# A change to a kernel

A Trainium2 kernel in Tile for eight cores. Each change is traced through the code before it is run; then its result is given, and at the end why.

## The inputs

From the reference program:

~~~python
kernel_name = 'mk_adaln_d1_jaxref_r8_90efab'
~~~

The reference program's inputs, by name, type and shape, before any split over the cores:

~~~text
L0_attn_x: bfloat16 [4, 1024, 128]
L0_attn_conv_w: bfloat16 [128, 1, 4]
L0_attn_conv_b: bfloat16 [128]
L0_attn_x_proj_dt_w: bfloat16 [64, 128]
L0_attn_dt_proj_w: bfloat16 [128, 64]
L0_attn_dt_proj_b: bfloat16 [128]
L0_attn_B_proj_w: bfloat16 [16, 128]
L0_attn_C_proj_w: bfloat16 [16, 128]
L0_attn_A_log: bfloat16 [128, 16]
L0_attn_D_param: bfloat16 [128]
L0_ffn_gate_w: bfloat16 [8, 128]
L0_ffn_gate_b: bfloat16 [8]
L0_ffn_w1: bfloat16 [8, 128, 176]
L0_ffn_b1: bfloat16 [8, 176]
L0_ffn_w3: bfloat16 [8, 128, 176]
L0_ffn_b3: bfloat16 [8, 176]
L0_ffn_w2: bfloat16 [8, 176, 128]
L0_ffn_b2: bfloat16 [8, 128]
L0_ffn_sw1: bfloat16 [128, 176]
L0_ffn_sb1: bfloat16 [176]
L0_ffn_sw3: bfloat16 [128, 176]
L0_ffn_sb3: bfloat16 [176]
L0_ffn_sw2: bfloat16 [176, 128]
L0_ffn_sb2: bfloat16 [128]
L0_c: bfloat16 [4, 128]
L0_wmod: bfloat16 [128, 768]
~~~

## The kernel

This version passes the check below.

~~~python
import ml_dtypes
import numpy as np
import concourse.bass as bass
import concourse.tile as tile
from concourse import mybir
from concourse.libnrt import (
    PhysicalAddress,
    get_dma_mask_from_physical,
    logical_to_physical_core_id,
)
F32 = mybir.dt.float32
F32R = mybir.dt.float32r
I32 = mybir.dt.int32
BF16 = mybir.dt.bfloat16
ACT = mybir.ActivationFunctionType
ALU = mybir.AluOpType
AX = mybir.AxisListType
POOL = mybir.EngineType.Pool
P = 128
NT = 4
T = 512
G = 16
E = 8
HP = 192
BP = {3, 5, 7, 9, 11, 13, 15}
CP = {0, 1, 2, 4, 5, 6, 8, 9, 10, 12, 13, 14}
GD = {7, 10}
MP = {3, 4, 5, 7, 8, 9}
QR = 16
def input_shard_spec():
    return {
        "L0_attn_x": (("core_a", "core_b"), None, None),
        "L0_c": (("core_a", "core_b"), None),
    }
def _constants():
    ident = np.eye(P)
    sel = np.broadcast_to(np.array([0.0, 1.0]), (P, 2))
    spread = np.zeros((P, P))
    for e in range(E):
        spread[e, e * QR : (e + 1) * QR] = 1.0
    return np.concatenate([ident, sel, spread], axis=1).astype(ml_dtypes.bfloat16)
def _route(arm, rank):
    src = int(arm) % 128
    lg = arm.logical - arm.logical % 8 + rank
    dst = logical_to_physical_core_id(lg, arm.node_id_4, trn_type="TRN2")
    pa = PhysicalAddress.from_phys(dst, node_id=arm.node_id_4)
    return pa, get_dma_mask_from_physical(src, dst)
def kernel(tc, ins, outs):
    nc = tc.nc
    I = {k.replace("L0_attn_", "a_").replace("L0_ffn_", "f_").replace("L0_", ""): v[tuple(slice(None) for _ in v.shape)] for k, v in ins.items()}
    out = outs[0]
    const_d = nc.inline_tensor(_constants(), name="const_tab")
    with (
        tc.sbuf_pool(name="const", bufs=1) as cp,
        tc.sbuf_pool(name="work", bufs=1) as wp,
        tc.sbuf_pool(name="scan", bufs=8) as sp,
        tc.psum_pool(name="psum", bufs=6) as pp,
        tc.psum_pool(name="psum_y", bufs=1) as py,
    ):
        E_ = mybir.EngineType
        half = nc.vector.snap(nc.vector.partition_id() % 2)
        carry = [cp.tile([P, 1], BF16, name=f"carry{q}") for q in range(G)]
        gather = [cp.tile([P, 8, 256], BF16, name=f"gather{k}") for k in range(2)]
        warm = cp.tile([P, T], BF16, name="warm")
        xh = cp.tile([P, P], BF16, name="xh")
        early = cp.tile([P, 1], BF16, name="early")
        with tc.manual_schedule(engines={E_.PE, E_.Activation, E_.DVE, E_.Pool}):
            nc.vector.memset(warm[:], 0.0)
            nc.vector.tensor_copy(early[:], warm[:, bass.ds(half, 1)])
            nc.vector.memset(xh[:], 1.0)
        for cq in carry:
            nc.vector.memset(cq[:], 0.0)
        for g in gather:
            nc.gpsimd.memset(g[:], 0.0)
        with tc.collective(
            replica_groups=[list(range(8))],
            shared_outs=[*(cq[:] for cq in carry), *(g[:] for g in gather)],
            sems=G + 4,
        ) as cc:
            for arm in tc.SwitchCoreId([POOL]):
                me = arm.logical % 8
                cc.wait_entry_barrier(synchronizes=[*(g[:] for g in gather), *(cq[:] for cq in carry)])
                if me % 2:
                    n = bin(_route(arm, me - 1)[1]).count("1")
                    for q in range(G):
                        cc.wait_inc(cc.sems[q], n, acquire=[carry[q][:]])
            with tc.manual_schedule(engines={E_.PE, E_.Activation, E_.DVE, E_.Pool}):
                _body(tc, nc, I, const_d, cp, wp, sp, pp, py, carry, gather, warm, xh, half, out, cc)
def _body(tc, nc, I, const_d, cp, wp, sp, pp, py, carry, gather, warm, xh, half, out, cc):
    V, S, GP, PE, SY = nc.vector, nc.scalar, nc.gpsimd, nc.tensor, nc.sync
    def ps(shape, dt=F32):
        return pp.tile(shape, dt, name="ps", tag="ps")
    def ct(shape, dt, name):
        return cp.tile(shape, dt, name=name)
    x = I["a_x"]
    const = ct([P, 258], BF16, "const")
    x_sb = ct([P, 2 * T], BF16, "x_sb")
    colb = ct([P, 4], BF16, "colb")
    rows = ct([40, P], BF16, "rows")
    wmod = ct([P, 6 * P], BF16, "wmod")
    convw = ct([P, 4], BF16, "convw")
    wx = ct([64, P], BF16, "wx")
    wdt = ct([P, 64], BF16, "wdt")
    alog = ct([P, 16], BF16, "alog")
    eps = ct([P, 1], F32, "eps")
    V.memset(eps[:], 1e-5)
    def warm_up(k, d=None):
        d = ps([P, T]) if d is None else d
        for _ in range(k):
            PE.matmul(d[:], warm[:, 0:P], warm[:], start=True, stop=True)
    d0 = ps([P, T])
    warm_up(9, d0)
    S.preload_act_table_set("natural_log_exp_and_others")
    S.dma_start(out=colb[:, 0:1], in_=I["c"][0, :].unsqueeze(1))
    S.dma_start(out=xh[0:3, :], in_=x[0, 509:512, :])
    S.dma_start(out=const[:], in_=const_d[:, :])
    SY.dma_start(
        out=x_sb[:].rearrange("p (s f) -> p s f", s=2),
        in_=x[0, :, :].rearrange("(s p j) d -> p s (j d)", s=2, j=NT),
    )
    SY.dma_start(out=wmod[:], in_=I["wmod"][:, :])
    SY.dma_start(out=alog[:], in_=I["a_A_log"][:, :])
    SY.dma_start(out=convw[:], in_=I["a_conv_w"][:, 0, :])
    SY.dma_start(out=colb[:, 1:2], in_=I["a_conv_b"].unsqueeze(1))
    SY.dma_start(out=wx[:], in_=I["a_x_proj_dt_w"][:, :])
    SY.dma_start(out=wdt[:], in_=I["a_dt_proj_w"][:, :])
    SY.dma_start(out=rows[0:16, :], in_=I["a_B_proj_w"][:, :])
    SY.dma_start(out=rows[16:32, :], in_=I["a_C_proj_w"][:, :])
    SY.dma_start(out=rows[32:40, :], in_=I["f_gate_w"][:, :])
    SY.dma_start(out=colb[:, 2:3], in_=I["a_dt_proj_b"].unsqueeze(1))
    SY.dma_start(out=colb[:, 3:4], in_=I["a_D_param"].unsqueeze(1))
    gateb = ct([P, E], BF16, "gateb")
    w1m = ct([P, E + 1, P], BF16, "w1m")
    w3m = ct([P, E + 1, P], BF16, "w3m")
    w1r = ct([P, 448], BF16, "w1r")
    w3r = ct([P, 448], BF16, "w3r")
    w2m = ct([P, E + 1, P], BF16, "w2m")
    w2r = ct([P, 4, P], BF16, "w2r")
    brow = ct([1, 2, 9 * 176 + 16], BF16, "brow")
    b2 = ct([E + 1, P], BF16, "b2")
    for i, n in ((0, "1"), (1, "3")):
        wm, wr = (w1m, w1r) if i == 0 else (w3m, w3r)
        wv = I["f_w" + n].rearrange("e d h -> d e h")
        SY.dma_start(out=wm[:, 0:E, :], in_=wv[:, :, 0:P])
        for q in range(3):
            SY.dma_start(
                out=wr[:, q * P : (q + 1) * P].rearrange("p (e r) -> p e r", e=E),
                in_=wv[:, :, P + QR * q : P + QR * (q + 1)],
            )
    for i, n in ((0, "1"), (1, "3")):
        SY.dma_start(out=brow[:, i, 0 : 8 * 176], in_=I["f_b" + n].rearrange("e h -> (e h)").unsqueeze(0))
        SY.dma_start(out=brow[:, i, 8 * 176 : 9 * 176], in_=I["f_sb" + n].unsqueeze(0))
    for i, n in ((0, "1"), (1, "3")):
        wm, wr = (w1m, w1r) if i == 0 else (w3m, w3r)
        SY.dma_start(out=wm[:, E, :], in_=I["f_sw" + n][:, 0:P])
        SY.dma_start(out=wr[:, 384:432], in_=I["f_sw" + n][:, P:176])
    for e in range(E):
        SY.dma_start(out=w2m[:, e, :], in_=I["f_w2"][e, 0:P, :])
    SY.dma_start(out=w2m[:, E, :], in_=I["f_sw2"][0:P, :])
    GP.memset(w2r[:, 3, :], 0.0)
    for lo in (0, 64):
        SY.dma_start(out=w2r[lo : lo + 48, 3, :], in_=I["f_sw2"][P:176, :])
    for q in range(3):
        SY.dma_start(out=w2r[:, q, :], in_=I["f_w2"][:, P + QR * q : P + QR * (q + 1), :])
    SY.dma_start(out=b2[0:E, :], in_=I["f_b2"][:, :])
    SY.dma_start(out=b2[E : E + 1, :], in_=I["f_sb2"].unsqueeze(0))
    SY.dma_start(out=gateb[:], in_=I["f_gate_b"].unsqueeze(0).to_broadcast([P, E]))
    ident = const[:, 0:128]
    sel = const[:, 128:130]
    sc = wp.tile([P, 2], F32, name="sc")
    s3 = wp.tile([P, 3], BF16, name="s3")
    st = wp.tile([P, 5, 6], F32, name="st")
    mv = wp.tile([P, 5, 2], F32, name="mv")
    ec = wp.tile([P, 1], F32, name="ec")
    S.activation(ec[:], colb[:, 0:1], ACT.Exp, scale=-1.0)
    nA = ct([P, G], F32, "nA")
    S.activation(nA[:], alog[:], ACT.Exp)
    split = [
        lambda: V.tensor_scalar(ec[:], ec[:], 1.0, None, ALU.add),
        lambda: V.reciprocal(ec[:], ec[:]),
        lambda: V.tensor_tensor(sc[:, 0:1], colb[:, 0:1], ec[:], ALU.mult),
        lambda: V.tensor_copy(s3[:, 0:1], sc[:, 0:1]),
        lambda: V.tensor_tensor(sc[:, 1:2], sc[:, 0:1], s3[:, 0:1], ALU.subtract),
        lambda: V.tensor_copy(s3[:, 1:2], sc[:, 1:2]),
        lambda: V.tensor_tensor(s3[:, 2:3], sc[:, 1:2], s3[:, 1:2], ALU.subtract),
    ]
    for j in range(4):
        V.bn_stats(st[:, j, :], x_sb[:, bass.ds(half * T + j * P, P)])
        if j:
            split[j - 1]()
    for j in range(4):
        V.bn_aggr(mv[:, j, :], st[:, j, :])
        split[j + 3]()
    def rstd_of(mv, n, name):
        v = wp.tile([P, n], F32, name=name + "v")
        S.activation(v[:], mv[:, :, 1], ACT.Ln, bias=eps[:])
        r = wp.tile([P, n], F32, name=name)
        S.activation(r[:], v[:], ACT.Exp, scale=-0.5)
        return r
    r1 = rstd_of(mv[:, 0:4, :], 4, "r1")
    V.bn_stats(st[:, 4, :], xh[:])
    V.bn_aggr(mv[:, 4, :], st[:, 4, :])
    r1h = rstd_of(mv[:, 4:5, :], 1, "r1h")
    x_my = ct([P, T], BF16, "x_my")
    V.tensor_copy(x_my[:], x_sb[:, bass.ds(half * T, T)])
    ident = const[:, 0:128]
    sel = const[:, 128:130]
    identr = ct([P, P], F32R, "identr")
    V.tensor_copy(identr[:], ident)
    identf = ct([P, P], F32, "identf")
    GP.tensor_copy(identf[:], ident)
    convf = wp.tile([P, 4], F32, name="convf")
    GP.tensor_copy(convf[:], convw[:])
    mask = ct([P, 1], F32, "mask")
    V.tensor_copy(mask[:], sel[:, bass.ds(half, 1)])
    mod_ps = ps([P, 5, 3])
    for i in range(5):
        PE.matmul(mod_ps[:, i, :], wmod[:, i * P : (i + 1) * P], s3[:], start=True, stop=True)
    gb_ps = ps([P, P])
    for i in range(3):
        PE.matmul(gb_ps[:], s3[:, i : i + 1].to_broadcast([P, P]), wmod[:, 5 * P :], start=(i == 0), stop=(i == 2))
    acc = [py.tile([P, 2, P], F32, name=f"acc{k}") for k in range(2)]
    def accm(j):
        return acc[j // 2][:, j % 2, :]
    for k in range(2):
        PE.matmul(
            acc[k][:],
            ident,
            x_my[:, 2 * k * P : (2 * k + 2) * P],
            start=True,
            stop=False,
            skip_group_check=True,
        )
    diagc = [ct([P, P], F32R, f"diagc{k}") for k in range(4)]
    for k in (3, 2, 1, 0):
        GP.tensor_scalar(diagc[k][:], identf[:], convf[:, k : k + 1], None, ALU.mult)
    mod = ct([P, 5], F32, "mod")
    sca1 = ct([P, 2], F32, "sca1")
    halo = ct([P, 2], F32, "halo")
    nm1 = wp.tile([P, 2], F32, name="nm1")
    V.scalar_tensor_tensor(nm1[:, 0:1], mv[:, 2:3, 0], -1.0, r1[:, 2:3], ALU.mult, ALU.mult)
    z = [wp.tile([P, P], F32R, name=f"z{j}") for j in range(5)]
    zf = [ps([P, T]) for _ in range(2)]
    zT = [t[:, 0 : 2 * P].rearrange("p (j d) -> p j d", j=2) for t in zf]
    zhT = ps([P, 4])
    warm_up(4, zf[0])
    hT = ct([P, T + 4], F32R, "hT")
    hv = hT[:, 4 : T + 4].rearrange("p (c j) -> p j c", j=NT)
    def norm1(j):
        V.tensor_scalar(
            z[j][:], x_my[:, j * P : (j + 1) * P], mv[:, j, 0:1], r1[:, j : j + 1], ALU.subtract, ALU.mult
        )
    norm1(0)
    S.activation(z[2][:], x_my[:, 2 * P : 3 * P], ACT.Identity, bias=nm1[:, 0:1], scale=r1[:, 2:3])
    V.scalar_tensor_tensor(nm1[:, 1:2], mv[:, 4:5, 0], -1.0, r1h[:], ALU.mult, ALU.mult)
    norm1(1)
    V.tensor_reduce(mod[:], mod_ps[:], AX.X, ALU.add)
    norm1(3)
    S.activation(z[4][:], xh[:], ACT.Identity, bias=nm1[:, 1:2], scale=r1h[:])
    for j in (0, 2, 1, 3):
        PE.matmul(zT[j // 2][:, j % 2, :], z[j][:], identr[:], start=True, stop=True)
    wr_ps = [ps([64, T]), ps([P, T])]
    wrv = [t[:].bitcast(BF16) for t in wr_ps]
    V.tensor_scalar(sca1[:, 0:1], mod[:, 1:2], 1.0, None, ALU.add)
    V.tensor_scalar(sca1[:, 1:2], mod[:, 4:5], 1.0, None, ALU.add)
    warm_up(2, wr_ps[1])
    PE.matmul(zhT[:], z[4][0:4, :], identr[0:4, 0:4], start=True, stop=True)
    PE.transpose(wrv[0][:, 0:P], wdt[:], ident)
    V.tensor_scalar(halo[:, 0:1], sca1[:, 0:1], mask[:], None, ALU.mult)
    V.tensor_scalar(halo[:, 1:2], mod[:, 0:1], mask[:], None, ALU.mult)
    V.tensor_scalar(hv[:, 0:2, :], zT[0], sca1[:, 0:1], mod[:, 0:1], ALU.mult, ALU.add)
    S.activation(hv[:, 2:4, :], zT[1], ACT.Identity, bias=mod[:, 0:1], scale=sca1[:, 0:1])
    S.preload_act_table_set("silu_and_others")
    V.tensor_scalar(hT[:, 1:4], zhT[:, 0:3], halo[:, 0:1], halo[:, 1:2], ALU.mult, ALU.add)
    wdtT = wp.tile([64, P], BF16, name="wdtT")
    V.tensor_copy(wdtT[:], wrv[0][:, 0:P])
    cols = ct([P, 4], F32, "cols")
    conv_b, dt_b, d_col = (cols[:, i : i + 1] for i in (1, 2, 3))
    V.tensor_copy(cols[:, 0:2], colb[:, 0:2])
    cv = ps([P, T])
    for k in (3, 2, 1, 0):
        PE.matmul(cv[:], diagc[k][:], hT[:, 1 + k : 1 + k + T], start=(k == 3), stop=(k == 0))
    m_ps = ps([P, T])
    PE.matmul(m_ps[:, 0:P], wx[:], wdtT[:], start=True, stop=True)
    PE.transpose(wrv[1][:, 0:40], rows[:], ident[0:40, 0:40])
    mg = ct([P, P], F32R, "mg")
    V.tensor_copy(mg[:], m_ps[:, 0:P])
    bcT = ct([P, 32], F32R, "bcT")
    V.tensor_copy(bcT[:], wrv[1][:, 0:32])
    xc = ct([P, T], F32R, "xc")
    S.activation(xc[:], cv[:], ACT.Silu, bias=conv_b)
    S.preload_act_table_set("softplus")
    gateT = ct([P, E], BF16, "gateT")
    V.tensor_copy(gateT[:], wrv[1][:, 32:40])
    V.tensor_copy(cols[:, 2:4], colb[:, 2:4])
    def clamp(dst, src, shape, name):
        sg = wp.tile(shape, F32, name=name + "_s")
        GP.tensor_scalar(sg[:], src, 0.0, 2.0, ALU.is_ge, ALU.mult)
        GP.tensor_scalar(sg[:], sg[:], -1.0, None, ALU.add)
        ab = wp.tile(shape, F32, name=name + "_a")
        GP.tensor_tensor(ab[:], src, sg[:], ALU.mult)
        GP.tensor_scalar(ab[:], ab[:], 0.25, None, ALU.max)
        GP.tensor_tensor(dst, ab[:], sg[:], ALU.mult)
    ga = ct([P, 1], F32, "ga")
    clamp(ga[:], mod[:, 2:3], [P, 1], "ga")
    diagd = ct([P, P], F32R, "diagd")
    dga = ct([P, 1], F32, "dga")
    GP.tensor_tensor(dga[:], ga[:], d_col, ALU.mult)
    GP.tensor_scalar(diagd[:], identf[:], dga[:], None, ALU.mult)
    gbr = wp.tile([P, P], F32, name="gbr")
    V.tensor_copy(gbr[:], gb_ps[:])
    gb = ct([P, P], BF16, "gb")
    clamp(gb[:], gbr[:], [P, P], "gb")
    b1c = ct([P, 2, 13], F32, "b1c")
    GP.memset(brow[:, :, 9 * 176 :], 0.0)
    GP.memset(w1r[:, 432:448], 0.0)
    GP.memset(w3r[:, 432:448], 0.0)
    rrow = ct([1, 2, 3, P], BF16, "rrow")
    for i in range(2):
        GP.tensor_copy(
            rrow[:, i, :, :].rearrange("p q (e r) -> p q e r", e=E),
            brow[:, i, 0 : 8 * 176].rearrange("p (e h) -> p e h", e=E)[:, :, P:176].rearrange(
                "p e (q r) -> p q e r", q=3
            ),
        )
    V.tensor_scalar(nA[:], nA[:], -1.0, None, ALU.mult)
    def brow_of(i, k):
        if k < 9:
            return brow[:, i, k * 176 : k * 176 + P]
        return rrow[:, i, k - 9, :] if k < 12 else brow[:, i, 8 * 176 + P :]
    rp = ps([P, T])
    warm_up(3, rp)
    PE.matmul(rp[:], mg[:], xc[:], start=True, stop=True)
    bc_ps = ps([P, NT, 32])
    for j in range(NT):
        PE.matmul(bc_ps[:, j, :], xc[:, j * P : (j + 1) * P], bcT[:], start=True, stop=True)
    dt = ct([P, T], BF16, "dt")
    S.activation(dt[:], rp[:], ACT.Softplus, bias=dt_b)
    S.preload_act_table_set("natural_log_exp_and_others")
    bc = ct([P, NT, 32], BF16, "bc")
    V.tensor_copy(bc[:], bc_ps[:])
    xg = ct([P, T], BF16, "xg")
    V.tensor_scalar(xg[:], xc[:], ga[:], None, ALU.mult)
    u = ct([P, T], BF16, "u")
    V.tensor_tensor(u[:], xg[:], dt[:], ALU.mult)
    bcast, av, bv, cv_ = {}, {}, {}, {}
    hs = {}
    def spread(n, halves=(0, 1), dummies=0):
        if n not in bcast:
            t32 = ps([P, T])
            warm_up(dummies, t32)
            bcast[n] = t32[:].bitcast(BF16).rearrange("p (i f) -> p i f", i=2)
        t = bcast[n]
        for i in halves:
            for j in range(NT):
                PE.transpose(
                    t[:, i, j * P : (j + 1) * P], bc[:, j, 16 * i + n : 16 * i + n + 1].to_broadcast([P, P]), ident
                )
        cv_[n] = t[:, 1, :]
    def decay(n):
        av[n] = sp.tile([P, T], BF16, name="a")
        S.activation(av[n][:], dt[:], ACT.Exp, scale=nA[:, n : n + 1])
    tbs = {}
    def keep_b(n):
        tbs[n] = sp.tile([P, T], BF16, name="tb")
        S.copy(tbs[n][:], bcast[n][:, 0, :])
    def drive(n):
        bv[n] = sp.tile([P, T], BF16, name="b")
        if n in BP:
            GP.tensor_tensor(bv[n][:], u[:], tbs[n][:], ALU.mult)
        else:
            V.tensor_tensor(bv[n][:], u[:], bcast[n][:, 0, :], ALU.mult)
    def keep_c(n):
        if n in CP:
            t = sp.tile([P, T], BF16, name="tcc")
            S.copy(t[:], bcast[n][:, 1, :])
            cv_[n] = t[:]
    def scan(n):
        hs[n] = sp.tile([P, T], BF16, name="h")
        V.tensor_tensor_scan(hs[n][:], av[n][:], bv[n][:], carry[n][:], ALU.mult, ALU.add)
    def send(n):
        for arm in tc.SwitchCoreId([POOL]):
            me = arm.logical % 8
            if me % 2 == 0:
                pa, m = _route(arm, me + 1)
                cc.remote_dma(
                    carry[n][:],
                    hs[n][:, T - 1 : T],
                    remote_sem=cc.sems[n],
                    pid=pa.pnc,
                    routing_id=pa.rid,
                    dma_engine_mask=m,
                )
    hcs = {}
    def combine(n):
        hcs[n] = sp.tile([P, T], BF16, name="hc")
        eng = GP if n in CP else V
        eng.tensor_tensor(hcs[n][:], hs[n][:], cv_[n], ALU.mult)
    def gather_y(n):
        for j in range(NT):
            PE.matmul(accm(j), hcs[n][:, j::NT], ident, start=False, stop=False, skip_group_check=True)
    def bias_columns():
        b1_ps = ps([P, T])
        bp = b1_ps[:, 0:26].rearrange("p (i k) -> p i k", i=2)
        for i in range(2):
            for k in range(13):
                for lo, hi in ((0, 64), (64, P)) if k == 12 else ((0, P),):
                    PE.matmul(bp[lo:hi, i, k : k + 1], brow_of(i, k), ident[0:1, 0:1], start=True, stop=True)
        return bp
    LA = 4
    for n in range(LA):
        spread(n)
    for j in range(NT):
        PE.matmul(accm(j), xc[:, j::NT], diagd[:], start=False, stop=False, skip_group_check=True)
    drive(0)
    decay(0)
    decay(1)
    keep_b(3)
    drive(1)
    drive(2)
    keep_c(0)
    scan(0)
    drive(3)
    for n in range(G):
        if n + 2 < G:
            decay(n + 2)
        if n:
            scan(n)
        if n + 3 < G and n + 3 not in BP:
            drive(n + 3)
        if n + LA < G:
            spread(n + LA, dummies=1)
        else:
            if n == 12:
                dw = ps([P, T])
                b1p = bias_columns()
            warm_up({12: 2, 13: 2, 14: 3, 15: 3}[n], dw)
        if n + 1 < G:
            keep_c(n + 1)
        if n + LA < G and n + LA in BP:
            keep_b(n + LA)
        if n >= 1 and n - 1 not in CP:
            combine(n - 1)
        send(n)
        if n and n + 3 < G and n + 3 in BP:
            drive(n + 3)
        if n in CP:
            combine(n)
        if n >= 3:
            gather_y(n - 3)
    gather_y(G - 3)
    warm_up(4, dw)
    gather_y(G - 2)
    combine(G - 1)
    gather_y(G - 1)
    gv_ = gb[:].unsqueeze(1)
    GP.tensor_tensor(w2m[:, 8:9, :], w2m[:, 8:9, :], gv_, ALU.mult)
    GP.tensor_tensor(w2r[:], w2r[:], gv_.to_broadcast([P, 4, P]), ALU.mult)
    GP.tensor_tensor(b2[:], b2[:], gb[0 : E + 1, :], ALU.mult)
    GP.tensor_tensor(w2m[:, 0:8, :], w2m[:, 0:8, :], gv_.to_broadcast([P, 8, P]), ALU.mult)
    warm_up(6, dw)
    st2 = wp.tile([P, NT, 6], F32, name="st2")
    mv2 = wp.tile([P, NT, 2], F32, name="mv2")
    rw = ct([P, NT, E + 2], BF16, "rw")
    r2 = []
    for k in range(2):
        for j in (2 * k, 2 * k + 1):
            V.bn_stats(st2[:, j, :], accm(j))
        for j in (2 * k, 2 * k + 1):
            V.bn_aggr(mv2[:, j, :], st2[:, j, :])
        r2.append(rstd_of(mv2[:, 2 * k : 2 * k + 2, :], 2, f"r2{k}"))
    GP.memset(rw[:], 1.0)
    V.tensor_copy(b1c[:], b1p)
    z2 = [wp.tile([P, P], BF16, name=f"z2{j}") for j in range(NT)]
    z2f = [ps([P, T]) for _ in range(2)]
    z2T = [t[:, 0:P].bitcast(BF16) for t in z2f]
    for j in range(NT):
        V.tensor_scalar(
            z2[j][:], accm(j), mv2[:, j, 0:1], r2[j // 2][:, j % 2 : j % 2 + 1], ALU.subtract, ALU.mult
        )
        PE.transpose(z2T[j // 2][:, (j % 2) * P : (j % 2 + 1) * P], z2[j][:], ident)
    h2 = ct([P, T], BF16, "h2")
    S.preload_act_table_set("silu_and_others")
    V.tensor_scalar(h2[:, 0:256], z2T[0], sca1[:, 1:2], mod[:, 3:4], ALU.mult, ALU.add)
    V.tensor_scalar(h2[:, 256:512], z2T[1], sca1[:, 1:2], mod[:, 3:4], ALU.mult, ALU.add)
    units = [8, 12, 9, 10, 11, 0, 1, 2, 3, 4, 5, 6, 7]
    NU = len(units)
    U = {}
    def cols_of(i):
        return T // 2 if units[i] == 12 else T
    def up(i):
        k = units[i]
        g3 = ps([P, T])
        g1 = ps([P, T])
        for g, wm, wr in ((g3, w3m, w3r), (g1, w1m, w1r)):
            if k < 9:
                PE.matmul(g[:], wm[:, k, :], h2[:], start=True, stop=True)
            elif k < 12:
                PE.matmul(g[:], wr[:, (k - 9) * P : (k - 8) * P], h2[:], start=True, stop=True)
            else:
                for q in range(2):
                    PE.matmul(
                        g[64 * q : 64 * q + 64, 0:256],
                        wr[:, 384:448],
                        h2[:, 256 * q : 256 * q + 256],
                        start=True,
                        stop=True,
                    )
        U[i] = [g1, g3]
    def evac(i):
        n = cols_of(i)
        t = sp.tile([P, T], BF16, name="g3s")
        c3 = b1c[:, 1, units[i] : units[i] + 1]
        if i in GD:
            V.tensor_scalar(t[:, 0:n], U[i][1][:, 0:n], c3, None, ALU.add)
        else:
            S.activation(t[:, 0:n], U[i][1][:, 0:n], ACT.Identity, bias=c3)
        U[i].append(t)
    def prod(i):
        k, n = units[i], cols_of(i)
        t = sp.tile([P, T], BF16, name="pr")
        V.scalar_tensor_tensor(t[:, 0:n], U[i][0][:, 0:n], b1c[:, 0, k : k + 1], U[i][2][:, 0:n], ALU.add, ALU.mult)
        U[i].append(t)
    def silu(i, part=None):
        n = cols_of(i)
        if not part:
            U[i].append(sp.tile([P, T], BF16, name="s"))
        w = slice(0, n) if part is None else slice(256 * part, 256 * part + 256)
        S.activation(U[i][4][:, w], U[i][3][:, w], ACT.Silu)
    rbm = {}
    def weigh(i, part=None):
        if i < 2:
            return
        k = units[i]
        if not part:
            U[i].append(sp.tile([P, T], BF16, name="s2"))
        w = slice(0, T) if part is None else slice(256 * part, 256 * part + 256)
        rb = rbm[k]
        (GP if i in MP else V).tensor_tensor(U[i][5][:, w], U[i][4][:, w], rb[:, w], ALU.mult)
    def down(i, part=None):
        k, t = units[i], U[i][-1]
        for j in range(NT) if part is None else (2 * part, 2 * part + 1):
            if k < 12:
                l, r = t[:, j * P : (j + 1) * P], w2m[:, k, :] if k < 9 else w2r[:, k - 9, :]
            else:
                lo = 64 * (j // 2)
                l, r = t[lo : lo + 64, (j % 2) * P : (j % 2 + 1) * P], w2r[lo : lo + 64, 3, :]
            PE.matmul(accm(j), l, r, start=False, stop=(i == NU - 1), skip_group_check=True)
    lg = ps([P, T])
    lgv = lg[:, 0 : NT * E].rearrange("p (j e) -> p j e", j=NT)
    g3a = ps([P, T])
    warm_up(1, lg)
    for q in range(2):
        PE.matmul(g3a[:, 256 * q : 256 * q + 256], w3m[:, E, :], h2[:, 256 * q : 256 * q + 256], start=True, stop=True)
        for j in (2 * q, 2 * q + 1):
            PE.matmul(lgv[:, j, :], h2[:, j * P : (j + 1) * P], gateT[:], start=True, stop=True)
    g1a = ps([P, T])
    PE.matmul(g1a[:], w1m[:, E, :], h2[:], start=True, stop=True)
    U[0] = [g1a, g3a]
    for i in range(1, 3):
        up(i)
    mx = wp.tile([P, NT], F32, name="mx")
    V.tensor_reduce(mx[:], lgv, AX.X, ALU.max)
    ex = wp.tile([P, NT, E], F32, name="ex")
    V.tensor_tensor(ex[:], lgv, mx[:].unsqueeze(2).to_broadcast([P, NT, E]), ALU.subtract)
    th = wp.tile([P, NT, E], F32, name="th")
    evac(0)
    S.activation(th[:], ex[:], ACT.Tanh, scale=0.5)
    for i in range(1, 3):
        evac(i)
    prod(0)
    silu(0)
    up(3)
    evac(3)
    dn = wp.tile([P, NT, E], F32, name="dn")
    V.tensor_scalar(dn[:], th[:], -1.0, 1.0, ALU.mult, ALU.add)
    V.tensor_scalar(th[:], th[:], 1.0, None, ALU.add)
    V.reciprocal(dn[:], dn[:])
    prod(1)
    silu(1)
    up(4)
    evac(4)
    V.tensor_tensor(ex[:], th[:], dn[:], ALU.mult)
    sm = wp.tile([P, NT], F32, name="sm")
    V.tensor_reduce(sm[:], ex[:], AX.X, ALU.add)
    prod(2)
    silu(2)
    up(5)
    evac(5)
    V.reciprocal(sm[:], sm[:])
    V.tensor_tensor(ex[:], ex[:], sm[:].unsqueeze(2).to_broadcast([P, NT, E]), ALU.mult)
    bi = wp.tile([P, NT, E], F32, name="bi")
    V.tensor_tensor(bi[:], ex[:], gateb[:].unsqueeze(1).to_broadcast([P, NT, E]), ALU.add)
    top = wp.tile([P, NT, 8], F32, name="top")
    for j in range(NT):
        V.max(top[:, j, :], bi[:, j, :])
    V.tensor_tensor(bi[:], bi[:], top[:, :, 1:2].to_broadcast([P, NT, E]), ALU.is_ge)
    V.tensor_tensor(rw[:, :, 0:E], ex[:], bi[:], ALU.mult)
    prod(3)
    rwT_ps = ps([P, T])
    rwTv = rwT_ps[:, 0 : T // 2].bitcast(BF16)
    warm_up(4, rwT_ps)
    for j in range(NT):
        PE.transpose(rwTv[0 : E + 1, j * P : (j + 1) * P], rw[:, j, 0 : E + 1], ident)
    rwT = wp.tile([E + 1, T], BF16, name="rwT")
    S.copy(rwT[:], rwTv[0 : E + 1, :])
    silu(3)
    rbr = ct([P, T], BF16, "rbr")
    rbr_ps = ps([P, T])
    warm_up(2, rbr_ps)
    PE.matmul(rbr_ps[:], const[0:E, 130:258], rwT[0:E, :], start=True, stop=True)
    S.copy(rbr[:], rbr_ps[:])
    for k in range(3):
        rbm[9 + k] = rbr
    for k in range(E):
        rbm[k] = ct([P, T], BF16, f"rb{k}")
        SY.dma_start(out=rbm[k][:], in_=rwT[k : k + 1, :].unsqueeze(1).to_broadcast([1, P, T]))
    weigh(3)
    prod(4)
    lag = {0: 6, 1: 6, 2: 7, 3: 7, 4: 8, 5: 9, 6: 10, 7: 11, 8: 12, 9: 14, 10: 12, 11: 13}
    for i in range(4, NU + 1):
        if i + 2 < NU:
            up(i + 2)
            evac(i + 2)
        if i < NU - 1:
            silu(i)
        if i + 1 < NU:
            prod(i + 1)
        if i == 4:
            weigh(2)
        if i in MP:
            weigh(i)
        if i > 4 and i - 1 not in MP and i < NU:
            weigh(i - 1)
        if i == NU - 1:
            for k in range(2):
                silu(i, k)
        for q in range(NU - 1):
            if lag[q] == i:
                down(q)
        if i == 7:
            for j in range(NT):
                PE.matmul(
                    accm(j), rwT[:, j * P : (j + 1) * P], b2[:], start=False, stop=False, skip_group_check=True
                )
    for k in range(2):
        weigh(NU - 1, k)
        down(9, k)
        down(NU - 1, k)
    o = [cp.tile([P, 256], BF16, name=f"o{k}") for k in range(2)]
    nc.vector.tensor_copy(o[0][:], acc[0][:].rearrange("p j d -> p (j d)"))
    nc.scalar.copy(o[1][:], acc[1][:].rearrange("p j d -> p (j d)"))
    gv = [g[:].rearrange("p (b s) f -> p b s f", s=2) for g in gather]
    for arm in tc.SwitchCoreId([POOL]):
        me = arm.logical % 8
        if me:
            pa, m = _route(arm, 0)
            for k in range(2):
                cc.remote_dma(
                    gather[k][:, me, :],
                    o[k][:],
                    remote_sem=cc.sems[G + 2 * k + me % 2],
                    pid=pa.pnc,
                    routing_id=pa.rid,
                    dma_engine_mask=m,
                )
        else:
            for k in range(2):
                for par in range(2):
                    rs = range(2 - par, 8, 2)
                    n = sum(bin(_route(arm, r)[1]).count("1") for r in rs)
                    cc.wait_inc(cc.sems[G + 2 * k + par], n, acquire=[gather[k][:, r, :] for r in rs])
    ov = out[:, :, :].rearrange("b (s p j) d -> p b s (j d)", s=2, j=NT)
    for k, q in ((0, nc.sync), (1, nc.scalar)):
        ok = ov[:, :, :, 256 * k : 256 * k + 256]
        q.dma_start(out=ok[:, 0, 0, :], in_=o[k][:])
        q.dma_start(out=ok[:, 1:4, 0, :], in_=gv[k][:, 1:4, 0, :])
        q.dma_start(out=ok[:, :, 1, :], in_=gv[k][:, :, 1, :])
~~~

## The check

Each version is built for the chip and then run in the instruction-level simulator with its race detector on. The run must end, and the outputs must be finite and agree with the reference within bounds. A version can fail by a data race, a semaphore race, a deadlock, NaN or inf, wrong values, a read of memory that it has not written, or a refusal by the build. The simulator fills memory that was never written with NaN and refuses most reads of bytes that still belong to an earlier tile. Tile gives a tile its slot at its first write; tiles of one tag take their slots in the order in which the code first writes them, while other ready work may be reordered; a deadlock over slots is found when the kernel is built. The race detector takes semaphore waits and drains, with what follows from them, as order. Queue order serves between TensorE's matmuls and transposes, except in the row-tile case below; on another engine it does not order a compute instruction's write after an earlier compute instruction's read, whatever the distance. It also counts as data races, when nothing orders them, two engines on one PSUM bank and 32-partition quadrant, reads included; two matmuls from different row tiles of one tiling mode into one bank and quadrant; and two Pool instructions in which different Q7 cores both read or both write the same 16 partitions, the cores being counted from each operand's start partition. A wait on an engine's compute instruction covers its earlier compute instructions. Most reads of SBUF or PSUM bytes last written under another tensor's name are refused, padding included.

## Change 1, to the kernel above

~~~diff
--- before.py
+++ after.py
@@ -29,16 +29,15 @@
 QR = 16
 def input_shard_spec():
     return {
-        "L0_attn_x": (("core_a", "core_b"), None, None),
+        "L0_attn_x": (("core_a", "core_b"), "hbm", None),
         "L0_c": (("core_a", "core_b"), None),
     }
 def _constants():
     ident = np.eye(P)
-    sel = np.broadcast_to(np.array([0.0, 1.0]), (P, 2))
     spread = np.zeros((P, P))
     for e in range(E):
         spread[e, e * QR : (e + 1) * QR] = 1.0
-    return np.concatenate([ident, sel, spread], axis=1).astype(ml_dtypes.bfloat16)
+    return np.concatenate([ident, spread], axis=1).astype(ml_dtypes.bfloat16)
 def _route(arm, rank):
     src = int(arm) % 128
     lg = arm.logical - arm.logical % 8 + rank
@@ -58,43 +57,39 @@
         tc.psum_pool(name="psum_y", bufs=1) as py,
     ):
         E_ = mybir.EngineType
-        half = nc.vector.snap(nc.vector.partition_id() % 2)
         carry = [cp.tile([P, 1], BF16, name=f"carry{q}") for q in range(G)]
         gather = [cp.tile([P, 8, 256], BF16, name=f"gather{k}") for k in range(2)]
         warm = cp.tile([P, T], BF16, name="warm")
-        xh = cp.tile([P, P], BF16, name="xh")
-        early = cp.tile([P, 1], BF16, name="early")
+        tail3 = cp.tile([P, 3], F32R, name="tail3")
         with tc.manual_schedule(engines={E_.PE, E_.Activation, E_.DVE, E_.Pool}):
             nc.vector.memset(warm[:], 0.0)
-            nc.vector.tensor_copy(early[:], warm[:, bass.ds(half, 1)])
-            nc.vector.memset(xh[:], 1.0)
+            nc.vector.memset(tail3[:].bitcast(F32), 0.0)
         for cq in carry:
             nc.vector.memset(cq[:], 0.0)
-        for g in gather:
-            nc.gpsimd.memset(g[:], 0.0)
         with tc.collective(
             replica_groups=[list(range(8))],
-            shared_outs=[*(cq[:] for cq in carry), *(g[:] for g in gather)],
-            sems=G + 4,
+            shared_outs=[*(cq[:] for cq in carry), *(g[:] for g in gather), tail3[:]],
+            sems=G + 1,
         ) as cc:
             for arm in tc.SwitchCoreId([POOL]):
                 me = arm.logical % 8
-                cc.wait_entry_barrier(synchronizes=[*(g[:] for g in gather), *(cq[:] for cq in carry)])
+                cc.wait_entry_barrier(synchronizes=[*(g[:] for g in gather), *(cq[:] for cq in carry), tail3[:]])
                 if me % 2:
                     n = bin(_route(arm, me - 1)[1]).count("1")
+                    cc.wait_inc(cc.sems[G], n, acquire=[tail3[:]])
                     for q in range(G):
                         cc.wait_inc(cc.sems[q], n, acquire=[carry[q][:]])
             with tc.manual_schedule(engines={E_.PE, E_.Activation, E_.DVE, E_.Pool}):
-                _body(tc, nc, I, const_d, cp, wp, sp, pp, py, carry, gather, warm, xh, half, out, cc)
-def _body(tc, nc, I, const_d, cp, wp, sp, pp, py, carry, gather, warm, xh, half, out, cc):
+                _body(tc, nc, I, const_d, cp, wp, sp, pp, py, carry, gather, warm, tail3, out, cc)
+def _body(tc, nc, I, const_d, cp, wp, sp, pp, py, carry, gather, warm, tail3, out, cc):
     V, S, GP, PE, SY = nc.vector, nc.scalar, nc.gpsimd, nc.tensor, nc.sync
     def ps(shape, dt=F32):
         return pp.tile(shape, dt, name="ps", tag="ps")
     def ct(shape, dt, name):
         return cp.tile(shape, dt, name=name)
     x = I["a_x"]
-    const = ct([P, 258], BF16, "const")
-    x_sb = ct([P, 2 * T], BF16, "x_sb")
+    const = ct([P, 2 * P], BF16, "const")
+    x_my = ct([P, T], BF16, "x_my")
     colb = ct([P, 4], BF16, "colb")
     rows = ct([40, P], BF16, "rows")
     wmod = ct([P, 6 * P], BF16, "wmod")
@@ -112,12 +107,8 @@
     warm_up(9, d0)
     S.preload_act_table_set("natural_log_exp_and_others")
     S.dma_start(out=colb[:, 0:1], in_=I["c"][0, :].unsqueeze(1))
-    S.dma_start(out=xh[0:3, :], in_=x[0, 509:512, :])
     S.dma_start(out=const[:], in_=const_d[:, :])
-    SY.dma_start(
-        out=x_sb[:].rearrange("p (s f) -> p s f", s=2),
-        in_=x[0, :, :].rearrange("(s p j) d -> p s (j d)", s=2, j=NT),
-    )
+    SY.dma_start(out=x_my[:], in_=x[0, :, :].rearrange("(p j) d -> p (j d)", j=NT))
     SY.dma_start(out=wmod[:], in_=I["wmod"][:, :])
     SY.dma_start(out=alog[:], in_=I["a_A_log"][:, :])
     SY.dma_start(out=convw[:], in_=I["a_conv_w"][:, 0, :])
@@ -166,11 +157,10 @@
     SY.dma_start(out=b2[E : E + 1, :], in_=I["f_sb2"].unsqueeze(0))
     SY.dma_start(out=gateb[:], in_=I["f_gate_b"].unsqueeze(0).to_broadcast([P, E]))
     ident = const[:, 0:128]
-    sel = const[:, 128:130]
     sc = wp.tile([P, 2], F32, name="sc")
     s3 = wp.tile([P, 3], BF16, name="s3")
-    st = wp.tile([P, 5, 6], F32, name="st")
-    mv = wp.tile([P, 5, 2], F32, name="mv")
+    st = wp.tile([P, NT, 6], F32, name="st")
+    mv = wp.tile([P, NT, 2], F32, name="mv")
     ec = wp.tile([P, 1], F32, name="ec")
     S.activation(ec[:], colb[:, 0:1], ACT.Exp, scale=-1.0)
     nA = ct([P, G], F32, "nA")
@@ -185,7 +175,7 @@
         lambda: V.tensor_tensor(s3[:, 2:3], sc[:, 1:2], s3[:, 1:2], ALU.subtract),
     ]
     for j in range(4):
-        V.bn_stats(st[:, j, :], x_sb[:, bass.ds(half * T + j * P, P)])
+        V.bn_stats(st[:, j, :], x_my[:, j * P : (j + 1) * P])
         if j:
             split[j - 1]()
     for j in range(4):
@@ -198,21 +188,13 @@
         S.activation(r[:], v[:], ACT.Exp, scale=-0.5)
         return r
     r1 = rstd_of(mv[:, 0:4, :], 4, "r1")
-    V.bn_stats(st[:, 4, :], xh[:])
-    V.bn_aggr(mv[:, 4, :], st[:, 4, :])
-    r1h = rstd_of(mv[:, 4:5, :], 1, "r1h")
-    x_my = ct([P, T], BF16, "x_my")
-    V.tensor_copy(x_my[:], x_sb[:, bass.ds(half * T, T)])
     ident = const[:, 0:128]
-    sel = const[:, 128:130]
     identr = ct([P, P], F32R, "identr")
     V.tensor_copy(identr[:], ident)
     identf = ct([P, P], F32, "identf")
     GP.tensor_copy(identf[:], ident)
     convf = wp.tile([P, 4], F32, name="convf")
     GP.tensor_copy(convf[:], convw[:])
-    mask = ct([P, 1], F32, "mask")
-    V.tensor_copy(mask[:], sel[:, bass.ds(half, 1)])
     mod_ps = ps([P, 5, 3])
     for i in range(5):
         PE.matmul(mod_ps[:, i, :], wmod[:, i * P : (i + 1) * P], s3[:], start=True, stop=True)
@@ -236,13 +218,11 @@
         GP.tensor_scalar(diagc[k][:], identf[:], convf[:, k : k + 1], None, ALU.mult)
     mod = ct([P, 5], F32, "mod")
     sca1 = ct([P, 2], F32, "sca1")
-    halo = ct([P, 2], F32, "halo")
-    nm1 = wp.tile([P, 2], F32, name="nm1")
+    nm1 = wp.tile([P, 1], F32, name="nm1")
     V.scalar_tensor_tensor(nm1[:, 0:1], mv[:, 2:3, 0], -1.0, r1[:, 2:3], ALU.mult, ALU.mult)
-    z = [wp.tile([P, P], F32R, name=f"z{j}") for j in range(5)]
+    z = [wp.tile([P, P], F32R, name=f"z{j}") for j in range(NT)]
     zf = [ps([P, T]) for _ in range(2)]
     zT = [t[:, 0 : 2 * P].rearrange("p (j d) -> p j d", j=2) for t in zf]
-    zhT = ps([P, 4])
     warm_up(4, zf[0])
     hT = ct([P, T + 4], F32R, "hT")
     hv = hT[:, 4 : T + 4].rearrange("p (c j) -> p j c", j=NT)
@@ -252,11 +232,9 @@
         )
     norm1(0)
     S.activation(z[2][:], x_my[:, 2 * P : 3 * P], ACT.Identity, bias=nm1[:, 0:1], scale=r1[:, 2:3])
-    V.scalar_tensor_tensor(nm1[:, 1:2], mv[:, 4:5, 0], -1.0, r1h[:], ALU.mult, ALU.mult)
     norm1(1)
     V.tensor_reduce(mod[:], mod_ps[:], AX.X, ALU.add)
     norm1(3)
-    S.activation(z[4][:], xh[:], ACT.Identity, bias=nm1[:, 1:2], scale=r1h[:])
     for j in (0, 2, 1, 3):
         PE.matmul(zT[j // 2][:, j % 2, :], z[j][:], identr[:], start=True, stop=True)
     wr_ps = [ps([64, T]), ps([P, T])]
@@ -264,14 +242,23 @@
     V.tensor_scalar(sca1[:, 0:1], mod[:, 1:2], 1.0, None, ALU.add)
     V.tensor_scalar(sca1[:, 1:2], mod[:, 4:5], 1.0, None, ALU.add)
     warm_up(2, wr_ps[1])
-    PE.matmul(zhT[:], z[4][0:4, :], identr[0:4, 0:4], start=True, stop=True)
     PE.transpose(wrv[0][:, 0:P], wdt[:], ident)
-    V.tensor_scalar(halo[:, 0:1], sca1[:, 0:1], mask[:], None, ALU.mult)
-    V.tensor_scalar(halo[:, 1:2], mod[:, 0:1], mask[:], None, ALU.mult)
     V.tensor_scalar(hv[:, 0:2, :], zT[0], sca1[:, 0:1], mod[:, 0:1], ALU.mult, ALU.add)
     S.activation(hv[:, 2:4, :], zT[1], ACT.Identity, bias=mod[:, 0:1], scale=sca1[:, 0:1])
     S.preload_act_table_set("silu_and_others")
-    V.tensor_scalar(hT[:, 1:4], zhT[:, 0:3], halo[:, 0:1], halo[:, 1:2], ALU.mult, ALU.add)
+    GP.tensor_copy(hT[:, 1:4], tail3[:])
+    for arm in tc.SwitchCoreId([POOL]):
+        me = arm.logical % 8
+        if me % 2 == 0:
+            pa, m = _route(arm, me + 1)
+            cc.remote_dma(
+                tail3[:],
+                hT[:, T + 1 : T + 4],
+                remote_sem=cc.sems[G],
+                pid=pa.pnc,
+                routing_id=pa.rid,
+                dma_engine_mask=m,
+            )
     wdtT = wp.tile([64, P], BF16, name="wdtT")
     V.tensor_copy(wdtT[:], wrv[0][:, 0:P])
     cols = ct([P, 4], F32, "cols")
@@ -608,7 +595,7 @@
     rbr = ct([P, T], BF16, "rbr")
     rbr_ps = ps([P, T])
     warm_up(2, rbr_ps)
-    PE.matmul(rbr_ps[:], const[0:E, 130:258], rwT[0:E, :], start=True, stop=True)
+    PE.matmul(rbr_ps[:], const[0:E, P : 2 * P], rwT[0:E, :], start=True, stop=True)
     S.copy(rbr[:], rbr_ps[:])
     for k in range(3):
         rbm[9 + k] = rbr
@@ -659,7 +646,7 @@
                 cc.remote_dma(
                     gather[k][:, me, :],
                     o[k][:],
-                    remote_sem=cc.sems[G + 2 * k + me % 2],
+                    remote_sem=cc.sems[2 * k + me % 2],
                     pid=pa.pnc,
                     routing_id=pa.rid,
                     dma_engine_mask=m,
@@ -669,7 +656,7 @@
                 for par in range(2):
                     rs = range(2 - par, 8, 2)
                     n = sum(bin(_route(arm, r)[1]).count("1") for r in rs)
-                    cc.wait_inc(cc.sems[G + 2 * k + par], n, acquire=[gather[k][:, r, :] for r in rs])
+                    cc.wait_inc(cc.sems[2 * k + par], n, acquire=[gather[k][:, r, :] for r in rs])
     ov = out[:, :, :].rearrange("b (s p j) d -> p b s (j d)", s=2, j=NT)
     for k, q in ((0, nc.sync), (1, nc.scalar)):
         ok = ov[:, :, :, 256 * k : 256 * k + 256]
~~~

### Trace

**Step 1. The hunks in order.**
- `input_shard_spec`: the second axis of `L0_attn_x` becomes `"hbm"`. `_constants` loses `sel`, so the table is 256 wide.
- `kernel`: `half`, `xh` and `early` go. `tail3` [P,3] F32R arrives with a memset, joins `shared_outs` and the barrier list, and odd cores wait on `cc.sems[G]`. The memsets of `gather` go. `sems` falls from 20 to 17.
- `_body` loads: `x_my` is loaded directly, while `x_sb` and the `xh` load go.
- Statistics: `st` and `mv` shrink to 4 rows. The `r1h`, `mask`, `halo`, `z[4]` and `zhT` work goes, which is one PSUM tile fewer under tag `ps`.
- Halo: `GP.tensor_copy(hT[:, 1:4], tail3[:])`, then a send from even cores.
- `const` slice for `rbr_ps`: `P : 2 * P`.
- Final gather: semaphores `2 * k + me % 2` in place of `G + 2 * k + me % 2`.

**Step 2. Shapes of the shard and the constants.** With the sequence split in two, `x[0]` should be [512, 128]. `"(p j) d -> p (j d)"` with j=4 gives p=128 and 512 columns, which fits `x_my`. The mesh definition that names `"hbm"` is not printed. The old code selected `half` by `partition_id() % 2` and `_route` pairs `me` with `me + 1`, so a split within core pairs agrees with both. In the table, `ident` fills 0:128 and `spread` 128:256, so `const[0:E, P : 2 * P]` reads the same data as 130:258 did. No `sel`, `mask`, `half` or `xh` remains in a printed line.

**Step 3. Do the three halo columns carry the right tokens?** `hv` places token t = 4c + j at column 4 + t. Tokens 509, 510 and 511 are at 513, 514 and 515, exactly `hT[:, T + 1 : T + 4]`. On the odd core they land in columns 1 to 3, and the convolution reads `1 + k` through `1 + k + T - 1`, so columns 1 to 515. Column 0 is never read. The values sent are already modulated, as the old `halo` line made them. Even cores hold zeros from the memset, which replaces the mask of zero. Values agree.

**Step 4. Legality of the new operands.** The Pool copy reads and writes SBUF only, both F32R, from partition 0, so each Q7 core stays on its own partitions. `memset` goes through a `bitcast(F32)` view of the same bytes. The remote DMA has F32R on both ends. The Trainium skill's DMA page says a float32r destination always counts as a cast, which only the GpSimd path can do. This transfer is issued in a `SwitchCoreId([POOL])` arm, so it is on that engine. The remote builder's own dtype test is not printed.

**Step 5. Order and liveness of `tail3`.** Local memset on Vector, then `wait_entry_barrier(synchronizes=[..., tail3[:]])`, then the remote write, then `wait_inc(cc.sems[G], n, acquire=[tail3[:]])`, then the Pool read. Could Pool block for ever? An odd core waits for the even partner's tail. The even core's copy reads its own memset `tail3`, then its send waits for `hv` from Vector and Scalar, neither of which depends on the odd core. The wait for the tail also precedes the sixteen carry waits, and the sender emits the tail before `send(0)`. The chain is acyclic.

**Step 6. PSUM slots.** Is a cycle made by dropping `zhT`? First writes are now d0, mod_ps, gb_ps, zf0, zf1, `wr_ps[1]`, `wr_ps[0]`, cv, m_ps. In a strict ring of six, `m_ps` would take gb_ps's slot, while `gbr` is copied after `mg` on Vector. That suspicion would also hit the passing version, where cv would be the ninth and take gb_ps's place, and Vector reaches `gbr` only after `mg`, which lies behind cv on TensorE. Slots come from a free pool, so a tile takes any free one. At `m_ps` the live tiles are gb_ps, `wr_ps[1]`, cv and perhaps `wr_ps[0]`; zf0 and zf1 are released once `hv` is written. Pressure falls by one tile.

**Step 7. Reused semaphores 0 to 3.** Carries raise `cc.sems[n]` on `me + 1`, always an odd core. The gather raises `cc.sems[2 * k + me % 2]` on rank 0: indices 0 and 1 for k=0, 2 and 3 for k=1. Does rank 0 ever receive a carry? Its rank is even, so `_route(arm, me + 1)` never names it, and `if me % 2` keeps it from the carry waits. On rank 0 only gather increments reach indices 0 to 3. Odd cores receive no gather increments, since every gather send goes to `_route(arm, 0)`. Index G=16 is the last of 17. No wait meets a foreign increment.

**Step 8. The removed memset of `gather`: who writes those bytes now?** On rank 0, ranks 1 to 7 write slots 1 to 7 of each `gather[k]`, and `acquire` covers r = 2, 4, 6 and 1, 3, 5, 7. The output reads `gv[k][:, 1:4, 0, :]`, slots 2, 4 and 6, and `gv[k][:, :, 1, :]`, slots 1, 3, 5 and 7. Slot 0 is unread there. Rank 0 is covered.

On ranks 1 to 7 the case differs. The three output DMAs stand after the `for arm` loop, outside any arm, so every core executes them. For rank 3, `gather[0]` and `gather[1]` are destinations of its remote DMA, and those bytes land on rank 0. No core routes a gather write to rank 3. The one local writer was `nc.gpsimd.memset(g[:], 0.0)`, which the diff deletes. So `q.dma_start(out=ok[:, 1:4, 0, :], in_=gv[k][:, 1:4, 0, :])` on rank 3 reads 3 × 256 bf16 per partition never written, and the next line reads 4 × 256 more. Those bytes hold the NaN fill.

**Step 9. Can that read escape notice?** The outputs of ranks 1 to 7 were mostly zeros in the passing version, so a comparison of values there seems unlikely. The check nevertheless names a read of unwritten memory as a failure by itself. Nothing in the barrier's `synchronizes` list writes data.

**Step 10. Weighing.** The halo exchange, the semaphore reuse and the PSUM change close. The read of `gather` on the seven other ranks happens on every schedule. It should be reported as an unwritten read at the output DMA; NaN in those outputs is the same fault seen later. A pass remains possible if only rank 0 is examined and a plain DMA may copy unwritten bytes. The forecast is a failure by reading memory never written.

Verdict before the run: it reads memory that it has not written, or goes out of bounds (chance of passing: 30 in 100).

### Result

The version read memory that it had not written, or went out of bounds.

~~~text
concourse.bass_interp.WorkerFailure: Worker process crashed during simulation: 2 (exit code 1), 3 (exit code 1), 4 (exit code 1), 5 (exit code 1), 6 (exit code 1), 7 (exit code 1), 8 (exit code 1)
Worker 2 raised RuntimeError: Attempt to read data for sbuf tensor gather0_125 (id: 22) accessed memory that's uninitialized
(The other workers' errors are in this exception's `raised`, and on stderr.)
~~~

## Trying a fix

Step 8 found this fault. The first line counts workers 2 to 8, likely ranks 1 to 7; the second quotes worker 2 on `gather0_125`, likely `gather[0]`. `gather[1]` has the same gap, so both memsets return before the barrier that already lists both tiles.

~~~diff
--- before.py
+++ after.py
@@ -67,4 +67,6 @@
         for cq in carry:
             nc.vector.memset(cq[:], 0.0)
+        for g in gather:
+            nc.gpsimd.memset(g[:], 0.0)
         with tc.collective(
             replica_groups=[list(range(8))],
~~~

Both tiles are written on every core before `wait_entry_barrier`, which orders the memsets before remote writes; no space is added. A hidden risk remains in the shared `cc.sems[0]` to `cc.sems[3]`: the join after the odd arms pads rank 0's carry counts, so gather increments from ranks 2 to 7 may be unordered against rank 0's carry waits. That could show as a semaphore race and weighs about evenly. Chance of passing: 48 in 100.

The patched version passed the check.

The pass confirms that the two memsets, the one removed part given back, cure the unwritten read; the patched version was not run on a chip. The race that the forecast feared on `cc.sems[0]` to `cc.sems[3]` was not reported, so it is not borne out. Slot 0 of each tile is written although no output DMA reads it; a memset of slots 1 to 7 would likely do, though no run tested it.

## Why change 1 failed

The deciding rule comes from the check: a plain DMA's read of SBUF bytes on a core that neither the core itself nor a peer's DMA into that core has written is refused, whatever peers have written into the tile of the same name on another core. Before the change, `nc.gpsimd.memset(g[:], 0.0)` gave every rank defined zeros in `gather`, so the output DMAs outside the arms were safe on ranks that receive nothing.

On a chip (not run) the DMAs would copy leftover SBUF bytes into the outputs of ranks 1 to 7. The passing kernel has zeros there and only rank 0 assembles all slots, so likely only the checker objects.

The trace in hindsight. Step 8 decided it: it followed the destination of each gather write and found no writer on seven ranks. Step 5 counts the order of the waits as a reason, but `cc.wait_inc` only declares a count and holds no engine; it is the Pool copy that reads `tail3` that waits, and the chain stays acyclic. Steps 2 and 4 rested partly on unprinted lines, the mesh behind `"hbm"` and the remote builder's dtype test. Step 7 is wrong that `if me % 2` keeps rank 0 from the carry waits and that only gather increments reach its indices 0 to 3: the join pads the other arms up to the largest count, and a scan after it waits for that count on rank 0 too. The reused semaphores needed a look for that reason; the check reported no race there. Step 10's reservation, that a plain DMA may copy unwritten bytes, is settled by the message: the simulator refuses the read. The patched version keeps the `tail3` exchange, the reuse of `cc.sems[2 * k + me % 2]` and the smaller PSUM demand, so the simulator accepts these; it settles nothing about the chip.

To carry over. When an initial memset is removed from a buffer that peers fill remotely, check on every rank who writes those bytes, especially where a later read stands outside the per-core arms and so runs on ranks that receive nothing.
